# A change to a kernel

A Trainium2 kernel in raw Bass. Each change is traced through the code before it is run; then its result is given, and at the end why.

## The inputs

From the reference program:

~~~python
kernel_name = 'mk_gnn_resnorm_d2_gnn_r8_3ee653'
~~~

The reference program's inputs, by name, type and shape:

~~~text
x: float32 [6250, 64]
src: int32 [200000]
dst: int32 [200000]
edge_type_32: int32 [200000]
edge_weight: float32 [200000]
L0_gnn_weight: float32 [4, 64, 64]
L0_gnn_w_comp: float32 [32, 4]
L0_gnn_bias: float32 [64]
L1_gnn_W: float32 [64, 64]
L1_gnn_b: float32 [64]
~~~

## The kernel

This version passes the check below. Parts that the changes do not touch are left out, as marked.

~~~python
import concourse.bass as bass
from concourse import mybir
from contextlib import ExitStack
N = 6250
E = 200000
D = 64
R = 32
B = 4
P = 128
CH = 8
U = 3
WIN = 44
CHUNKS = -(-E // P)
ITERS = CHUNKS // (CH * U)
# ... lines 15 to 21 left out
TILES = -(-N // P)
WB = 107
NPAD = TILES * P + max(WIN, WB)
BATCH_TILES = (7, 7, 7, 7, 7, 6, 4, 4)
BATCHES = len(BATCH_TILES)
BATCH = max(BATCH_TILES)
FIRST_TILE = [sum(BATCH_TILES[:b]) for b in range(BATCHES + 1)]
HALF = B // 2
EXTRA = -(-N // WIN)
DENSE = U * CH
# ... lines 32 to 34 left out
DENSE_CHUNKS = ITERS * DENSE
SPREAD = 7
LANE = P // QUAD
LEAST = 91
BLK = TILES * WB
KEYS = TILES * SPREAD
REACH = SPREAD - 1
OWN = SPREAD - 2
OVER = 4
DENSE_OF = [range(s * CH, s * CH + CH) for s in range(U)]
PAIRS = DENSE // 2
NODES_OF = [OWN] * (DENSE - 1) + [SPREAD]
# ... lines 47 to 49 left out
FIRST_APPLIED = TURNED_AT[0]
FIRST_REGULAR = 5
FIRST_STEPS = FIRST_REGULAR * U
# ... lines 53 to 58 stand in the diff
OPEN = (8, 18, 27, 36, 46, 54, 59)
QUOTA = {1: (1, 1, 1), 2: (1, 1, 1), 3: (2, 1, 2), 4: (3, 2, 2), 5: (3, 3, 3), 6: (3, 3, 3)}
AHEAD_FROM = 5
SLOT = BATCH * P
EARLY_SLOTS = (TILES - BATCH_TILES[-1]) * P // SLOT
FREED_BY = [min(b for b in range(BATCHES) if FIRST_TILE[b + 1] * P >= (v + 1) * SLOT) for v in range(EARLY_SLOTS)]
# ... lines 65 to 76 left out
def tiles_done(b):
    return FIRST_TILE[batches_done(b)]
# ... lines 79 to 89 left out
def plan_visits():
    steps, waiting = {}, []
    for i in range(ITERS):
        last = max([e for e in QUOTA if TURNED_AT[e] + 2 <= i], default=0)
# ... lines 94 to 101 left out
    late, joined = waiting[:LATE[-1]], [b for b, _, _, _ in waiting[LATE[-1]:]]
# ... lines 103 to 114 left out
REST_AT = len(UNITS) - len(REST)
LATE_AT = BEGUN[-1]
UNIT_WORDS = [(FIRST_TILE[end] - FIRST_TILE[k] + bool(with_partial)) * WB for _, k, end, with_partial in UNITS]
# ... lines 118 to 124 stand in the diff
TAKE_AFTER = [n + 1 for n in TRANSFORM_AFTER]
BEGIN_AFTER = [min(n + 1, len(REST) - 1) for n in TAKE_AFTER]
NORM_AFTER = [min(n + 2, len(REST) - 1) for n in TAKE_AFTER]
# ... lines 128 to 131 left out
assert 0 < TAIL <= CH and FIRST_TILE[-1] == TILES and GROUPS <= 2 * P
assert len(TURNED_AT) == BATCHES - 1 and sum(n for _, n in KEY_PIECES) == ITERS
assert (B * SPREAD) <= LANE and TAIL <= QUAD and N - 1 + WB <= NPAD
LAST = N - (TILES - 1) * P
def gnn_two_layers(nc, x, src, dst, etype, eweight, w0, w_comp, bias0, w1, bias1, out):
# ... lines 137 to 144 left out
    table = nc.dram_tensor("x1_table", (TILES * P, D), f32, kind="Internal").ap()
# ... lines 146 to 148 left out
    SRC, DST, TYPE, WEIGHT = range(4)
    COLUMN = {SRC: 0, DST: 1, WEIGHT: 2}
    ctx = ExitStack()
    with ctx:
        def sb(name, shape, dt=f32):
            return ctx.enter_context(nc.sbuf_tensor(name, shape, dt))
        def pb(name, shape):
            return ctx.enter_context(nc.psum_tensor(name, shape, f32))
        def sem(name):
            return ctx.enter_context(nc.semaphore(name))
# ... lines 159 to 169 left out
        over_top = sb("over_top", [P, 8])
        over_ok = sb("over_ok", [P, OVER])
        over_chunk = sb("over_chunk", [1, OVER], i32)
# ... lines 173 to 178 stand in the diff
        edges = sb("edges", [P, 3, CHUNKS])
        sources, dests, weights = (edges[:, COLUMN[a], :] for a in (SRC, DST, WEIGHT))
        idx = sb("idx", [P, U, CH], i32)
        gathered_rows = sb("gathered_rows", [P, U, CH, D + 4])
        y_room = gathered_rows[:, 1, :, :].rearrange("p c f -> p (c f)")[:, 0:BATCH * D].rearrange("p (t f) -> p t f", f=D)
# ... lines 184 to 200 left out
        LO_WORDS, NODE_WORDS, KEY_WORDS = 3 * PAIRS * P, PAIRS * KEYS, DENSE_CHUNKS // 2
# ... lines 202 to 205 left out
        hi_key, lo_key, node_key = (first_room[:, at:at + KEY_WORDS].bitcast(f16).rearrange("p (i j) -> p i j", j=DENSE)
                                    for at in key_words_at[0:3])
# ... lines 208 to 213 stand in the diff
        w_words = first_room[:, key_words_at[3]:key_words_at[3] + 3 * KEY_WORDS].bitcast(i32).rearrange("p (i v) -> p i v", i=ITERS)
        setup_at = [0]
# ... lines 216 to 227 left out
        over_mask, chunk_number, over, over_number = (setup_words(2 * CH).rearrange("p (h c) -> p h c", h=2) for _ in range(4))
        over_count = setup_words(2)
        row_third, row_in_third = setup_words(1), setup_words(1)
        lo_of, hi_of, first_of, next_of = (setup_words(2 * CH).rearrange("p (h c) -> p h c", h=2) for _ in range(4))
# ... lines 232 to 237 left out
        carry_hot = sb("carry_hot", [P, PAIRS, TILES, 2], bf16)
# ... lines 239 to 260 left out
        x_nodes = sb("x_nodes", [P, TILES, D + 1])
# ... lines 262 to 308 left out
        inv_deg = sb("inv_deg", [P, TILES])
        deg_scratch = sb("deg_scratch", [P, TILES])
        types_ps = pb("types_ps", [P, 512])
        coefs_ps = pb("coefs_ps", [P, 512])
        turn_ps = [types_ps, coefs_ps]
        partial_ps = coefs_ps[:, 64:64 + WB]
# ... lines 315 to 318 left out
        key_iota = key_words.bitcast(f16).rearrange("p (v t) -> p v t", t=2)
# ... lines 320 to 325 left out
        node_ps = pb("node_ps", [P, 512])
        visit_ps = [coefs_ps[:, at:at + WB] for at in (176, 284, 392)]
        dense_ps = [pb("dense_ps", [P, 512]), node_ps, types_ps, sums_ps[2]]
# ... lines 329 to 334 stand in the diff
        params_loaded = sem("params_loaded")
        dst_loaded = sem("dst_loaded")
        consts_ready = sem("consts_ready")
# ... lines 338 to 367 left out
        coefs_ready = sem("coefs_ready")
        hits_ready = sem("hits_ready")
        coefs_weighted = sem("coefs_weighted")
# ... lines 371 to 394 left out
        x1_stored = sem("x1_stored")
# ... lines 396 to 403 left out
        rows_read = sem("rows_read")
# ... lines 405 to 433 left out
        over_step = sem("over_step")
        overs_known = sem("overs_known")
        overs_spread = sem("overs_spread")
        overs_read = sem("overs_read")
        no_node_zeroed = sem("no_node_zeroed")
# ... lines 439 to 444 stand in the diff
        N_PARAMS = 4 + 2 + 1 + 5 + 2
        WHOLE = 16 * CH
        PER_PASS = [ITERS * WHOLE + (16 * TAIL if s == 0 else 0) for s in range(U)]
        FREE = 2 * U + 1
# ... lines 449 to 452 left out
        TYPE_TURNS = (ITERS + 1) // 2
        ALL_HOTS = DENSE_CHUNKS + FREE_HOTS
# ... lines 455 to 460 stand in the diff
        def slot_is_free(step):
            return step + FREE - (U - 1)
        def load_passes(engine):
            engine.wait_ge(passes_ready, 1)
            return engine.value_load(n_passes[0:1, 0:1], min_val=1, max_val=EXTRA + 1)
        def load_early(engine):
            engine.wait_ge(early_ready, 1)
            return engine.value_load(early_flag[0:1, 0:1], min_val=0, max_val=1)
        def turned_before(h):
            return sum(at < h for at in TURNED_AT)
        def tiles_of(b):
            return slice(FIRST_TILE[b], FIRST_TILE[b + 1])
        def nodes_of(b):
            return slice(FIRST_TILE[b] * P, FIRST_TILE[b + 1] * P)
        def norm_of(b):
            return next((n, of) for n, of in enumerate(NORMS_OF_Y) if b in of)
        def stats_at(layer, b):
            return norm_of(b)[1].index(b) * BATCH if layer else 0
        def norm_columns(layer, n):
            return slice(0, BATCH * len(NORMS_OF_Y[n]) if layer else BATCH)
        def halves_of(b):
            middle = (BATCH_TILES[b] + 1) // 2
            return (0, middle), (middle, BATCH_TILES[b])
        def even(n):
            return [(0, n - n % 16), (n - n % 16, n)]
        def load_rows(queue, a):
            to = edge_rows[:, COLUMN[a], :, :] if a == WEIGHT else edge_rows[:, COLUMN[a], :, :].bitcast(i32)
# ... lines 488 to 490 left out
            for t0, t1 in zip(cuts, cuts[1:]):
                loaded = first_rows_loaded if (a, t0) == (SRC, 0) else rows_loaded[a]
                queue.dma_start(to[:, t0:t1, :], rows[t0 * P:t1 * P, :].rearrange("(t p) e -> p t e", p=P)).then_inc(loaded, 16)
            queue.wait_ge(room_zeroed, 1)
            for p0, p1 in even(LEFT):
                queue.dma_start(to[p0:p1, BLOCKS - 1, :], rows[whole + p0:whole + p1, :]).then_inc(rows_loaded[a], 16)
        def load_unit(queue, u):
# ... lines 498 to 510 left out
            queue.dma_start(slots[v][:, 0:(FIRST_TILE[end] - FIRST_TILE[k]) * WB],
                         block_table[b * P:(b + 1) * P, FIRST_TILE[k] * WB:FIRST_TILE[end] * WB]).then_inc(unit_loaded[v], 16)
# ... lines 513 to 516 left out
        def _(sp):
# ... lines 518 to 538 left out
            sp.dma_start(x_nodes[:, 0:TILES - 1, 0:D], x[0:(TILES - 1) * P, :].rearrange("(t p) f -> p t f", p=P)).then_inc(x_loaded, 16)
            for p0, p1 in even(LAST):
                sp.dma_start(x_nodes[p0:p1, TILES - 1, 0:D], x[(TILES - 1) * P + p0:(TILES - 1) * P + p1, :]).then_inc(x_loaded, 16)
            for r in range(2):
                sp.sem_inc(blocks_stored[r], 16)
                sp.sem_inc(partials_stored[r], 16 * FIRST_PARTIAL[r])
# ... lines 545 to 549 left out
            def fetch_rows(i):
# ... lines 551 to 554 left out
                if v == 0 and n:
                    sp.wait_ge(rows_read, FETCHED[n - 1] * U + U + FREE)
                first = sum(FETCHED_ROWS[:v])
                for r in range(first, first + FETCHED_ROWS[v], REGISTERS):
                    end = min(r + REGISTERS, first + FETCHED_ROWS[v])
                    _, found = nc.values_load_multi_w_load_instructions(
                        listed_rows[n:n + 1, r:end], engines=[mybir.EngineType.SP], min_val=0, max_val=(N - 1) * D * 4,
                        skip_runtime_bounds_check_because="sources are rows of x, as the reference takes them")
                    for p, at in zip(range(r, end), found):
                        sp.dma_start(fetched_rows[p:p + 1, :].bitcast(u8), x_bytes[:, bass.ds(at, D * 4)]).then_inc(rows_fetched[n % 2], 16)
# ... lines 565 to 572 left out
            def load_last_types(k, r):
# ... lines 574 to 576 left out
                sp.sem_inc(types_loaded[r], TYPE_LOADS - 16 * TAIL)
            def store_block(b, h):
                done = tiles_done(h)
                sp.wait_ge(chunk_copied, b * DENSE + DENSE + FREE_BANKS)
                sp.dma_start(block_table[bass.ds(b * P, P), done * WB:BLK],
                             blocks_out[:, h % 2, done:TILES, :].rearrange("p h w -> p (h w)")).then_inc(blocks_stored[h % 2], 16)
            def store_partial(b, h):
                sp.wait_ge(partial_taken, b + 1)
                sp.dma_start(partial_table[bass.ds(b * P, P), :], partials[:, h % 2, :]).then_inc(partials_stored[h % 2], 16)
# ... lines 586 to 611 left out
            with sp.If(early == 0):
# ... lines 613 to 620 left out
                sp.sem_inc(room_free, 1)
            sp.wait_ge(y_normed, BATCHES)
            sp.dma_start(out[FIRST_TILE[-2] * P:(TILES - 1) * P, :].rearrange("(t p) f -> p t f", p=P),
                         h_nodes[:, FIRST_TILE[-2]:TILES - 1, :]).then_inc(y_stored, 16)
            for p0, p1 in even(LAST):
                sp.dma_start(out[(TILES - 1) * P + p0:(TILES - 1) * P + p1, :], h_nodes[p0:p1, TILES - 1, :]).then_inc(y_stored, 16)
            sp.wait_ge(y_stored, 16 * (BATCHES + 2))
        @block.gpsimd
        def _(pool):
# ... lines 630 to 648 left out
            nc.gpsimd.memset(gathered_rows[:, :, :, D:D + 1], 1.0).then_inc(consts_ready, 1)
            nc.gpsimd.iota(key_iota_f, pattern=[[1, KEYS], [0, 2]], base=0, channel_multiplier=0,
                           allow_small_or_imprecise_dtypes=True).then_inc(consts_ready, 1)
            def gather_group(step, s, chunks, rows):
                pool.wait_ge(idx_ready, step + 1)
                pool.sem_inc(gathers_begun, 1)
# ... lines 655 to 660 left out
            pool.sem_inc(counts_reset, 1)
# ... lines 662 to 677 left out
            def reset_counts(kk):
                pool.wait_ge(group_summed, kk * STEPS + FREE)
                pool.sem_inc(gathers_begun, 1)
                pool.inc_swdge_sem(rows_gathered, PER_PASS, mode="sub")
                pool.drain().then_inc(counts_reset, 1)
            def gather_all(layer, k):
                step0 = (k + passes if layer else k) * STEPS
                rows = table[:, :] if layer else x[:, :]
# ... lines 686 to 701 left out
            def preset(b):
                ts = tiles_of(b)
                pool.wait_ge(x1_normed, b + 1)
                nc.gpsimd.tensor_tensor(h_nodes[:, ts, :], x_nodes[:, ts, 0:D], bias1_bc[:, :].unsqueeze(1).to_broadcast([P, BATCH_TILES[b], D]),
                                        ALU.add).then_inc(y_preset, 1)
            pool.wait_ge(params_loaded, 16 * N_PARAMS)
# ... lines 708 to 721 stand in the diff
            with pool.If(early == 0):
                pool.wait_ge(room_free, 1)
                for b in range(BATCHES):
                    preset(b)
                pool.wait_ge(x1_stored, 16 * BATCHES)
# ... lines 727 to 729 left out
        def _(act):
            load_rows(act, SRC)
            rows = edge_rows[:, SRC, :, :]
            def take_sources(m):
# ... lines 734 to 736 left out
                nc.scalar.copy(sources[:, t * P:t * P + n], turn_ps[m % 2][:, 0:n]).then_inc(sources_ready, 1)
            def index_group(done, step, g, s, chunks, count):
                act.wait_ge(done, slot_is_free(step))
                nc.scalar.copy(idx[:, s, 0:chunks], sources[:, bass.ds(g * CH, chunks)]).then_inc(idx_ready, count)
# ... lines 741 to 744 left out
            for s in range(U):
                index_group(rows_read, s, s, s, CH, 1)
# ... lines 747 to 764 left out
            def take_turned(a, to, taken):
                for m in range(TURNS):
# ... lines 767 to 770 left out
                    nc.scalar.copy(to[:, t * P:t * P + n], turn_ps[at % 2][:, 0:n]).then_inc(taken, 1)
# ... lines 772 to 785 left out
            def copy_part(step, q, count):
                act.wait_ge(rows_read, step + 1 + FREE)
                act.wait_ge(group_summed, step - 1 + FREE)
                nc.scalar.copy(parts[:, q, :, :], parts_ps[:, 0:QUADS * D].rearrange("p (k f) -> p k f", f=D)).then_inc(part_copied, count)
            def take_root(layer, b):
                act.wait_ge(var_ready, layer * BATCHES + b + 1)
                of = norm_columns(layer, b)
                nc.scalar.activation(std[:, of], var_eps[:, of], ACT.Sqrt).then_inc(std_ready, 1)
# ... lines 794 to 797 left out
            def store_x1(b):
                act.wait_ge(x1_normed, b + 1)
                act.dma_start(table[nodes_of(b), :].rearrange("(t p) f -> p t f", p=P),
                              x_nodes[:, tiles_of(b), 0:D]).then_inc(x1_stored, 16)
            def clear_upper(b):
                act.wait_ge(nodes_out, b + 1)
                nc.scalar.copy(acc1[D:P, nodes_of(b)], zero[D:P, 0:1].to_broadcast([P - D, BATCH_TILES[b] * P])).then_inc(upper_cleared, 1)
# ... lines 805 to 820 left out
            def begin_block(b, u, h):
# ... lines 822 to 825 left out
                nc.scalar.copy(blocks_out[:, h % 2, :, LEAST:WB], zero[:, 0:1].unsqueeze(2).to_broadcast([P, TILES, WB - LEAST])).then_inc(tail_zeroed, 1)
            def offsets_of(b, s):
                _, found = nc.values_load_multi_w_load_instructions(
                    offsets[0:1, b, DENSE_OF[s].start:DENSE_OF[s].stop], engines=[mybir.EngineType.Activation], min_val=0, max_val=WB - SPREAD,
                    skip_runtime_bounds_check_because="take_starts limits every offset to 0 to WB - SPREAD")
                return found
            def copy_chunk(b, h, j, offset):
# ... lines 833 to 838 left out
                nc.scalar.copy(blocks_out[:, h % 2, :, bass.ds(offset, nodes)],
                               dense_ps[j % 4][:, 0:nodes * TILES].rearrange("p (w h) -> p h w", h=TILES)).then_inc(chunk_copied, 1)
# ... lines 841 to 843 left out
            with act.If(early == 1):
                def index(step):
                    if step < ITERS * U:
                        index_group(rows_read, step, step, step % U, CH, 1)
                    else:
                        index_group(rows_read, step, step, 0, TAIL, U)
# ... lines 850 to 929 left out
        def _(pe):
            pe.sem_inc(group_summed, FREE)
            pe.sem_inc(rows_read, FREE)
            pe.sem_inc(dense_summed, FREE_HOTS)
            pe.sem_inc(block_applied, FIRST_APPLIED)
# ... lines 935 to 981 left out
            for n, (bank, (i0, i1)) in enumerate(zip(START_BANKS, START_ITERS)):
# ... lines 983 to 986 left out
                nc.tensor.matmul(bank[:, 0:(i1 - i0) * DENSE], ident[:, 0:1].to_broadcast([P, P]),
                                 dests[:, i0 * DENSE:i1 * DENSE], start=True, stop=True).then_inc(starts_spread, 1)
            nc.tensor.matmul(window_ps[:, 508:508 + TAIL], ident[:, 0:1].to_broadcast([P, P]),
                             dests[:, DENSE_CHUNKS:CHUNKS], start=True, stop=True).then_inc(starts_spread, 1)
# ... lines 991 to 1007 left out
            def sum_chunk(b, h, j):
# ... lines 1009 to 1022 left out
                if j < DENSE - 1:
                    pe.wait_ge(chunk_copied, n + 1)
                    for w in range(3):
                        nc.tensor.matmul(seam, lo_hot[:, w, j // 2, :, j % 2], carry_hot[:, j // 2, :, j % 2],
                                         start=(w == 0), stop=(w == 2), skip_group_check=True)
            def sum_parts(step, s, q, use, chunks, count, fetched=None, part=None):
                first, end = part or (0, chunks)
                pe.wait_ge(rows_gathered[s], use)
                if fetched is not None and end == chunks:
# ... lines 1032 to 1034 left out
                for c in range(first, end):
                    lane, k = c % QUAD * LANE, c // QUAD
                    rows = fetched_rows[:, :] if fetched is not None and c == chunks - 1 else gathered_rows[:, s, c, 0:D]
                    last = nc.tensor.matmul(parts_ps[lane:lane + LANE, D * k:D * k + D], chunk_factors[:, q, c, :],
                                            rows, start=True, stop=True)
                if end == chunks:
                    last.then_inc(rows_read, count)
            def place_parts(step, q, chunks, count, part=None):
# ... lines 1043 to 1045 left out
                pe.wait_ge(window_added, step + FREE)
# ... lines 1047 to 1049 left out
                                                places[:, q, k, HALF * h:HALF * h + HALF, :].rearrange("p b w -> p (b w)"),
                                                start=(k == 0), stop=(k == quads - 1))
                if k == quads - 1:
                    last.then_inc(group_summed, count)
# ... lines 1054 to 1063 stand in the diff
                for c in range(TAIL):
                    last = nc.tensor.matmul(tail_sums, gathered_rows[:, 0, c, 1:D + 1], tail_factors[:, c, :],
                                            start=(c == 0), stop=(c == TAIL - 1))
                last.then_inc(tail_summed, 1)
            def sum_group(layer, step, s, q, use, chunks, count):
# ... lines 1069 to 1071 left out
                for j in range(chunks):
                    if layer == 0:
                        for h in range(2):
                            last = nc.tensor.matmul(sums_ps[s][D * h:D * h + D, 0:HALF * WIN], gathered_rows[:, s, j, 0:D],
                                                    factors[:, q, j, HALF * h:HALF * h + HALF, :].rearrange("p b w -> p (b w)"),
                                                    start=(j == 0), stop=(j == chunks - 1))
                    else:
                        last = nc.tensor.matmul(sums_ps[s][0:D + 1, 0:WIN], gathered_rows[:, s, j, 0:D + 1],
# ... lines 1080 to 1084 left out
            def apply_block(b, h):
                done = tiles_done(h)
# ... lines 1087 to 1094 left out
            def transform(layer, b, bank):
                for t in range(BATCH_TILES[b]):
                    cols = slice((FIRST_TILE[b] + t) * P, (FIRST_TILE[b] + t + 1) * P)
                    if layer == 0:
                        to = bank[:, t * D:(t + 1) * D]
# ... lines 1100 to 1130 left out
            def transform_near(b):
                bank = y_ps[b % 2]
                if b == 0:
                    pe.wait_ge(self_added, 2 * BATCHES)
                    pe.wait_ge(over_added, OVER)
# ... lines 1136 to 1146 left out
            with pe.If(early == 1):
# ... lines 1148 to 1182 left out
                for i in range(FIRST_REGULAR, ITERS):
# ... lines 1184 to 1186 left out
                    for s in range(U):
# ... lines 1188 to 1194 left out
                        if turns is not None and s == 1:
                            pe.wait_ge(nodes_read, turns + 1)
                        if turned is not None and s == 2:
# ... lines 1198 to 1211 left out
                            pe.wait_ge(partial_taken, i)
                        if s == 1 and tiles_done(i - 1):
                            apply_block(i - 1, i - 1)
                        for u in range(BEGUN[step], BEGUN[step + 1]):
                            sum_unit_of_block(u, visit_ps[u - BEGUN[step]])
                        if mixed:
# ... lines 1218 to 1223 stand in the diff
                        if turned is not None and s > 0:
                            turn_x1(turned, s - 1, parts_ps, 1)
# ... lines 1226 to 1245 left out
                pe.wait_ge(window_added, ALL_SUMMED)
# ... lines 1247 to 1262 left out
            with pe.If(early == 0):
                pe.wait_ge(starts_copied, 1)
                with pe.Fori(0, passes) as k:
                    pe.wait_ge(counts_reset, k + 1)
                    pe.sem_inc(passes_begun, 1)
# ... lines 1268 to 1273 left out
                pe.wait_ge(window_added, passes * STEPS + FREE)
# ... lines 1275 to 1283 left out
                with pe.Fori(0, passes) as k:
                    kk = k + passes
                    pe.wait_ge(counts_reset, kk + 1)
                    pe.sem_inc(passes_begun, 1)
# ... lines 1288 to 1291 left out
                pe.wait_ge(window_added, passes * 2 * STEPS + FREE)
# ... lines 1293 to 1297 left out
        def _(dve):
# ... lines 1299 to 1307 left out
            dve.sem_inc(window_added, FREE)
            dve.sem_inc(chunk_copied, FREE_BANKS)
            dve.sem_inc(hots_ready, 1)
            dve.sem_inc(place_ready, 1)
            dve.sem_inc(part_copied, 1)
            dve.sem_inc(types_hot, FREE_TYPES)
            dve.sem_inc(partial_taken, FIRST_APPLIED)
            dve.sem_inc(coefs_weighted, 1)
            dve.sem_inc(factors_ready, 1)
# ... lines 1317 to 1380 left out
            nc.vector.scalar_tensor_tensor(tests[:, :, 3, :], next_of[:, :, :], most - REACH, first_of[:, :, :], ALU.add, ALU.subtract).then_inc(over_step, 1)
            nc.vector.scalar_tensor_tensor(tests[:, :, 4, :], first_of[:, :, :], most + 1.0, next_of[:, :, :], ALU.add, ALU.subtract).then_inc(test_step, 1)
            dve.wait_ge(over_step, 1)
            nc.vector.scalar_tensor_tensor(over, tests[:, :, 3, :], float(OWN), over_mask, ALU.is_gt, ALU.mult).then_inc(over_step, 1)
            dve.wait_ge(over_step, 2)
            nc.vector.tensor_reduce(over_count, over, AX.X, ALU.add).then_inc(over_step, 1)
            dve.wait_ge(over_step, 3)
# ... lines 1388 to 1394 left out
            nc.vector.tensor_scalar(worst[:, :], worst[:, :], most, float(OVER + 1), ALU.is_gt, ALU.mult).then_inc(test_step, 1)
            dve.wait_ge(test_step, 6)
            nc.vector.tensor_tensor(worst[:, :], worst[:, :], over_count, ALU.add).then_inc(firsts_ready, 1)
            nc.vector.tensor_tensor(over_number, over, chunk_number, ALU.mult).then_inc(over_step, 1)
            dve.wait_ge(over_step, 4)
# ... lines 1400 to 1450 left out
            nc.vector.tensor_scalar(bounds[:, 3:4], bounds[:, 1:2], float(LEAST - SPREAD), None, ALU.is_lt).then_inc(early_step, 1)
# ... lines 1452 to 1473 left out
            nc.vector.tensor_scalar(over_ok[:, :], over_top[:, 0:OVER], 0.0, None, ALU.is_gt).then_inc(over_step, 1)
            nc.vector.tensor_scalar(over_chunk[:, :], over_top[0:1, 0:OVER], -1.0, 0.0, ALU.add, ALU.max).then_inc(over_step, 1)
# ... lines 1476 to 1489 left out
            def take_starts():
# ... lines 1491 to 1494 left out
                nc.vector.tensor_scalar(offsets[:, :, :], start_room, 0.0, float(WB - SPREAD), ALU.max, ALU.min).then_inc(offsets_ready, 1)
            def make_keys(piece):
# ... lines 1497 to 1499 left out
                source, local, weight = (of_chunks[:, COLUMN[a], :, :] for a in (SRC, DST, WEIGHT))
                begin = starts[:, its, :]
                hi, rest, to_next = key_room[0][:, 0:n, :], key_room[1][:, 0:n, :], key_room[2][:, 0:n, 0:DENSE - 1]
                done = piece * KEY_STEPS
                at = [0]
                def step(instruction):
                    at[0] += 1
                    instruction.then_inc(key_step, 1)
                    dve.wait_ge(key_step, done + at[0])
                if done:
                    dve.wait_ge(key_step, done)
# ... lines 1511 to 1523 left out
            def make_hots(b, s):
# ... lines 1525 to 1541 left out
                nc.vector.tensor_tensor(lo_hot[:, 2, q0:q1, :, :], compared(P), keys(lo_key, P), ALU.is_equal).then_inc(lo_hots_ready, 1)
# ... lines 1543 to 1553 left out
            def compare_types(k, use, r, s, chunks, count):
                halves, rows = -(-chunks // 4), min(chunks, 4) * R
                dve.wait_ge(types_loaded[r], (k * TYPE_TURNS + use + 1) * TYPE_LOADS)
                nc.vector.tensor_tensor(type_hot[0:rows, s, 0:halves, :], type_rows[0:rows, r, 2 * s:2 * s + halves, :],
                                        type_of_row[0:rows, :].unsqueeze(2).to_broadcast([rows, halves, P]),
                                        ALU.is_equal).then_inc(types_hot, count)
            def weigh_parts(step, g, q, chunks, count):
# ... lines 1561 to 1563 left out
                nc.vector.tensor_copy(key_now.unsqueeze(2), window_keys[:, :, bass.ds(g, 1)]).then_inc(key_taken, count)
                dve.wait_ge(factors_ready, step + 1)
                nc.vector.tensor_tensor(chunk_hits[:, 0:chunks, :], chunk_iota.unsqueeze(1).to_broadcast(spread),
                                        dests[:, cols].unsqueeze(2).to_broadcast(spread), ALU.is_equal).then_inc(hits_ready, count)
# ... lines 1568 to 1572 left out
                dve.wait_ge(rows_read, step - 1 + FREE)
# ... lines 1574 to 1580 left out
                dve.wait_ge(group_summed, step - 1 + FREE)
                dve.wait_ge(key_taken, step + 1)
                quads = -(-chunks // QUAD)
                nc.vector.tensor_tensor(places[:, q, 0:quads, :, :].rearrange("p k b w -> p k (b w)"),
                                        window_row[:, :, :].rearrange("p b w -> p (b w)").unsqueeze(1).to_broadcast([P, quads, B * WIN]),
                                        key_now[:, 0:quads].unsqueeze(2).to_broadcast([P, quads, B * WIN]),
                                        ALU.is_equal).then_inc(place_ready, count)
            def weigh(layer, step, g, q, chunks, count):
                cols = bass.ds(g * CH, chunks)
                dve.wait_ge(factors_ready, step + 1)
                nc.vector.tensor_tensor(hits[:, 0:chunks, :], win_iota.unsqueeze(1).to_broadcast([P, chunks, WIN]),
                                        local_dst[:, cols].unsqueeze(2).to_broadcast([P, chunks, WIN]),
                                        ALU.is_equal).then_inc(hits_ready, count)
                dve.wait_ge(group_summed, step + FREE)
# ... lines 1595 to 1611 left out
            def add_window(layer, step, g, s, count):
                node = dve.value_load(base_int[0:1, bass.ds(g, 1)], min_val=0, max_val=N)
                dve.wait_ge(group_summed, step + 1 + FREE)
                dve.wait_ge(window_added, step + FREE)
# ... lines 1616 to 1623 left out
            def first_windows(done):
                whole = (GROUPS - 1) * CH
                nc.vector.tensor_copy(base[:, :], first_base[0:1, :]).then_inc(done, 1)
                nc.vector.tensor_copy(base_int[:, :], first_base[0:1, :]).then_inc(done, 1)
                nc.vector.tensor_tensor(local_dst[:, 0:whole].rearrange("p (g c) -> p g c", c=CH),
                                        dests[:, 0:whole].rearrange("p (g c) -> p g c", c=CH),
                                        first_base[:, 0:GROUPS - 1].unsqueeze(2).to_broadcast([P, GROUPS - 1, CH]),
                                        ALU.subtract).then_inc(done, 1)
                nc.vector.tensor_tensor(local_dst[:, whole:CHUNKS], dests[:, whole:CHUNKS],
                                        first_base[:, GROUPS - 1:GROUPS].to_broadcast([P, TAIL]),
                                        ALU.subtract).then_inc(done, 1)
            def move_windows(done, k):
                dve.wait_ge(done, k * 3 + 4)
                nc.vector.tensor_scalar(base[:, :], base[:, :], float(WIN), float(N), ALU.add, ALU.min).then_inc(done, 1)
                nc.vector.tensor_scalar(local_dst[:, :], local_dst[:, :], float(WIN), None, ALU.subtract).then_inc(done, 1)
                dve.wait_ge(done, k * 3 + 6)
                nc.vector.tensor_copy(base_int[:, :], base[:, :]).then_inc(done, 1)
# ... lines 1641 to 1651 left out
            def begin_norm(layer, b):
                step = norm_step_of(layer, b)
                of = norm_columns(layer, b)
# ... lines 1655 to 1661 left out
                nc.vector.tensor_tensor(var_eps[:, of], var_eps[:, of], half_diff[:, of], ALU.add).then_inc(var_ready, 1)
            def end_norm(layer, b):
                step = norm_step_of(layer, b)
                of = norm_columns(layer, b)
# ... lines 1666 to 1673 left out
                if b < (len(NORMS_OF_Y) if layer else BATCHES) - 1:
                    step(nc.vector.scalar_tensor_tensor(neg_mean_rstd[:, of], mean[:, of], -1.0, rstd[:, of], ALU.mult, ALU.mult), 11)
                    dve.sem_inc(norm_ready, 1)
# ... lines 1677 to 1688 left out
            def take_x1(b, bank):
# ... lines 1690 to 1697 left out
                nc.vector.tensor_tensor(x_nodes[:, ts, 0:D], x_nodes[:, ts, 0:D], above, ALU.add).then_inc(x1_step, 1)
                dve.wait_ge(x1_step, 2 * b + 2)
                take_stats(0, b)
            def invert_degs(to, degs, scratch, done):
                nc.vector.tensor_scalar(scratch, degs, TINY, None, ALU.max).then_inc(deg_step, 1)
                dve.wait_ge(deg_step, done + 1)
                nc.vector.reciprocal(scratch, scratch).then_inc(deg_step, 1)
                dve.wait_ge(deg_step, done + 2)
                nc.vector.scalar_tensor_tensor(to, degs, 0.0, scratch, ALU.is_gt, ALU.mult).then_inc(deg_step, 1)
                dve.wait_ge(deg_step, done + 3)
# ... lines 1708 to 1717 left out
            def begin_norm_of_y(b):
                dve.wait_ge(h_step, b + 1)
                take_stats(1, b)
                n, of = norm_of(b)
                if b == of[-1]:
                    begin_norm(1, n)
            def end_norm_of_y(b):
                n, of = norm_of(b)
                if b == of[-1]:
                    end_norm(1, n)
            with dve.If(early == 1):
# ... lines 1729 to 1739 left out
                for step in range(FIRST_STEPS):
# ... lines 1741 to 1750 left out
                    if step == U:
                        dve.wait_ge(rows_listed, 16)
                        nc.vector.tensor_scalar(listed_rows, listed_rows, float(D * 4), None, ALU.mult).then_inc(bytes_listed, 1)
                    if step in FIRST_KEYS_AT:
                        make_keys(FIRST_KEYS_AT.index(step))
# ... lines 1756 to 1759 left out
                def read_nodes(blocks):
                    _, nodes = nc.values_load_multi_w_load_instructions(
                        base_int[0:1, blocks[0] * U:blocks[-1] * U + 1:U], engines=[mybir.EngineType.DVE], min_val=0, max_val=N,
                        skip_runtime_bounds_check_because="a window begins at the least of some destinations, which lie in 0 to N - 1")
# ... lines 1764 to 1773 left out
                def add_unit(u, of, node):
                    dve.wait_ge(unit_read, u + 1)
                    settled = u - 1 if u and abs(UNITS[u][0] - UNITS[u - 1][0]) > 1 else u
# ... lines 1777 to 1797 stand in the diff
                        skip_runtime_bounds_check_because="a node of a listed chunk is one of N, and the first chunk's first stands where none is listed")
                    dve.wait_ge(self_added, 2 * BATCHES)
                    dve.wait_ge(upper_cleared, BATCHES)
                    dve.wait_ge(over_summed, 1)
                    dve.wait_ge(unit_added, u)
                    for m, node in enumerate(nodes):
                        if m:
                            dve.wait_ge(over_added, m)
                        nc.vector.tensor_tensor(acc1[0:D, bass.ds(node, 1)], acc1[0:D, bass.ds(node, 1)], over_sums[:, m:m + 1],
                                                ALU.add).then_inc(over_added, 1)
                def add_tail(u):
                    node = dve.value_load(base_int[0:1, ITERS * U:ITERS * U + 1], min_val=0, max_val=N)
                    dve.wait_ge(tail_summed, 1)
                    dve.wait_ge(over_added, OVER)
                    dve.wait_ge(unit_added, u)
                    nc.vector.tensor_tensor(acc1[0:D, bass.ds(node, WIN)], acc1[0:D, bass.ds(node, WIN)], tail_sums,
# ... lines 1814 to 1821 left out
                for i in range(FIRST_REGULAR, ITERS):
                    turns = TURNED_AT.index(i) if i in TURNED_AT else None
                    turned = TURNED_AT.index(i - 1) if i - 1 in TURNED_AT else None
                    taken = turned_before(i - 1)
                    for s in range(U):
                        step = i * U + s
                        if s == 1 and turns is not None:
                            take_x1(turns, parts_ps)
                        types(i, i // 2, i, s)
                        back(*divmod(step - U, U))
                        front(*divmod(step - 1, U), (step - 1) % 2)
                        if taken and s == 1:
                            dve.wait_ge(self_added, 2 * taken)
                            dve.wait_ge(upper_cleared, taken)
                        take_of(step - 1)
                        if s == 0 and turned is not None:
                            end_norm(0, turned)
                        if s < U - 1:
                            make_hots(i, s + 1)
                        elif i < ITERS - 1:
                            make_hots(i + 1, 0)
                        if s == 0 and turns is not None:
                            add_bias(turns)
                        if s == 0 and i == ITERS - 1:
                            add_bias(BATCHES - 1)
                        if step >= KEPT_FROM:
# ... lines 1848 to 1855 stand in the diff
                back(ITERS - 1, 0)
                front(ITERS - 1, U - 1, 0)
                take_of(ITERS * U - 1)
                weigh_parts(ITERS * U, ITERS * U, 1, TAIL, U)
                take_partial(ITERS - 1, ITERS - 1)
                for c in range(TAIL):
                    last = nc.vector.tensor_scalar(tail_factors[:, c, :], win_iota, tail_local[:, c:c + 1],
                                                   weights[:, DENSE_CHUNKS + c:DENSE_CHUNKS + c + 1], ALU.is_equal, ALU.mult)
# ... lines 1864 to 1881 left out
                for u in range(late[5] + 4, len(UNITS)):
# ... lines 1883 to 1888 left out
                    if n == OVER_AT + 1:
                        dve.wait_ge(over_added, OVER)
# ... lines 1891 to 1975 left out
~~~

## The check

Each version is built for the chip and then run in the instruction-level simulator with its race detector on. The run must end, and the outputs must be finite and agree with the reference within bounds. A version can fail by a data race, a semaphore race, a deadlock, NaN or inf, wrong values, a read of memory that it has not written, or a refusal by the build. The simulator fills memory that was never written with NaN and refuses most reads of bytes that still belong to an earlier tile.

## Change 1, to the kernel above

~~~diff
--- before.py
+++ after.py
@@ -53,6 +53,7 @@
 TWO_HOTS = (5, 8, 12)
 FIRST_KEYS_AT = (2, 4, 10)
 LATER_KEYS_AT = (12, 21, 30, 40, 49)
+LISTED_AT = (51, 53, 55, 57)
 KEY_PIECES = [(0, 1), (1, 4), (5, 10)] + [(15 + 10 * m, 10) for m in range(5)]
 MOST_KEYS = 10
 CHECKED_AT = TURNED_AT[-1]
@@ -118,7 +119,7 @@
 LATE_SLOT = max(UNIT_WORDS[LATE_AT:])
 SLOTS = 27
 COMPLETES = [max(n for n, (b, _, _, _) in enumerate(REST) if b < at) for at in TURNED_AT]
-OVER_AT = 26
+OVER_AT = 8
 TAIL_AT = 40
 KEPT_AT = {0: (40, 48), 10: (48, 56), 20: (56, 65)}
 TRANSFORM_AFTER = [max(n + 1, OVER_AT + 5 * b + 2) for b, n in enumerate(COMPLETES)]
@@ -173,6 +174,8 @@
         over_node = sb("over_node", [1, OVER], i32)
         over_idx = sb("over_idx", [P, OVER], i32)
         over_weights = sb("over_weights", [P, OVER])
+        over_early = sb("over_early", [P, OVER])
+        over_rows = sb("over_rows", [P, BATCH_TILES[-1], OVER])
         n_passes = sb("n_passes", [1, 1], i32)
         next_first = sb("next_first", [P, 2, 4], i32)
         worst = sb("worst", [P, 2])
@@ -208,6 +211,8 @@
         starts = sb("starts", [P, ITERS, DENSE], mybir.dt.int16)
         key_room = [sb(f"key_room{q}", [P, MOST_KEYS, DENSE]) for q in range(3)]
         last_offsets = key_room[0][0:1, :, :].rearrange("p i j -> p (i j)")[:, 0:ITERS]
+        over_lo = key_room[1][:, :, :].rearrange("p i j -> p (i j)")[:, 0:P]
+        over_hi = key_room[2][:, :, :].rearrange("p i j -> p (i j)")[:, 0:BATCH_TILES[-1]]
         tail_factors = key_room[0][:, :, :].rearrange("p i j -> p (i j)")[:, 0:TAIL * WIN].rearrange("p (c w) -> p c w", w=WIN)
         w_parts = first_room[:, key_words_at[3]:key_words_at[3] + 3 * KEY_WORDS].bitcast(bf16)
         w_part = w_parts.rearrange("p (i w j) -> p i w j", w=3, j=DENSE)
@@ -329,6 +334,7 @@
         window_ps, parts_ps = sums_ps[0], sums_ps[1]
         over_ps = sums_ps[2]
         over_sums = coefs_ps[0:D, 0:OVER]
+        over_rows_ps = coefs_ps[:, 500:500 + BATCH_TILES[-1]]
         tail_sums = partial_ps[0:D, 0:WIN]
         y_ps = [window_ps, parts_ps]
         x_loaded = sem("x_loaded")
@@ -439,6 +445,7 @@
         over_weighed = sem("over_weighed")
         over_gathered = sem("over_gathered")
         over_summed = sem("over_summed")
+        over_placed = sem("over_placed")
         over_added = sem("over_added")
         y_stored = sem("y_stored")
         block = ctx.enter_context(nc.Block())
@@ -455,6 +462,8 @@
         ALL_COPIED = DENSE_CHUNKS + FREE_BANKS
         ALL_SUMMED = STEPS + FREE
         KEY_STEPS = 10
+        OVER_FIRST = 6
+        OVER_STEPS = 5
         FIRST_PARTIAL = [next(b // 2 for b in range(FIRST_APPLIED, ITERS) if b % 2 == r) for r in range(2)]
         START_ITERS = [(i0, min(i0 + 512 // DENSE, ITERS)) for i0 in range(0, ITERS, 512 // DENSE)]
         START_BANKS = [dense_ps[0][:, :], node_ps[:, :], parts_ps[:, :], window_ps[:, 400:512]]
@@ -708,14 +717,17 @@
             with pool.If(early == 1):
                 pool.wait_ge(blocks_stored[0], 16 * ((ITERS + 1) // 2) + 16)
                 pool.wait_ge(block_applied, ITERS)
-                for b in range(BATCHES):
+                for b in range(BATCHES - 1):
                     preset(b)
-                pool.wait_ge(x1_stored, 16 * BATCHES)
-                pool.wait_ge(rows_read, ALL_SUMMED)
+                pool.wait_ge(x1_stored, 16 * (BATCHES - 1))
+                pool.wait_ge(rows_read, ITERS * U + FREE)
                 pool.wait_ge(over_weighed, 1)
                 for m in range(OVER):
                     pool.indirect_dma_start(gathered_rows[:, 2, m, 0:D], None, table[:, :],
                                             bass.IndirectOffsetOnAxis(ap=over_idx[:, m:m + 1], axis=0)).then_inc(over_gathered, 16)
+                preset(BATCHES - 1)
+                pool.wait_ge(x1_stored, 16 * BATCHES)
+                pool.wait_ge(rows_read, ALL_SUMMED)
                 for c in range(TAIL):
                     pool.indirect_dma_start(gathered_rows[:, 0, c, 0:D], None, table[:, :],
                                             bass.IndirectOffsetOnAxis(ap=idx[:, 0, c:c + 1], axis=0)).then_inc(tail_gathered, 16)
@@ -1054,10 +1066,16 @@
             def sum_over():
                 pe.wait_ge(over_gathered, 16 * OVER)
                 pe.wait_ge(over_weighed, 1)
+                for t in range(BATCH_TILES[-1]):
+                    nc.tensor.matmul(over_sums, x_nodes[:, FIRST_TILE[-2] + t, 1:D + 1], over_rows[:, t, :],
+                                     start=(t == 0), stop=False, skip_group_check=True)
                 for m in range(OVER):
-                    last = nc.tensor.matmul(over_sums[:, m:m + 1], gathered_rows[:, 2, m, 1:D + 1], over_weights[:, m:m + 1],
-                                            start=True, stop=True)
+                    last = nc.tensor.matmul(over_sums[:, m:m + 1], gathered_rows[:, 2, m, 1:D + 1], over_early[:, m:m + 1],
+                                            start=False, stop=True, skip_group_check=True)
                 last.then_inc(over_summed, 1)
+            def place_over(m):
+                pe.wait_ge(over_step, OVER_FIRST + (m + 1) * OVER_STEPS)
+                nc.tensor.matmul(over_rows_ps, over_lo, over_hi, start=True, stop=True).then_inc(over_placed, 1)
             def sum_tail():
                 pe.wait_ge(tail_gathered, 16 * TAIL)
                 pe.wait_ge(tail_weighed, 1)
@@ -1218,6 +1236,8 @@
                             look_up_coefs(step, s, CH, 1, [1])
                         else:
                             look_up(i, s)
+                        if s == 2 and i in LISTED_AT:
+                            place_over(LISTED_AT.index(i))
                         if turns is not None and s == 0:
                             pe.wait_ge(window_added, (i - 1) * U + 1 + FREE)
                             transform(0, turns, parts_ps)
@@ -1777,21 +1797,33 @@
                     if settled > 0:
                         dve.wait_ge(unit_added, settled)
                     nc.vector.tensor_tensor(acc1[:, bass.ds(node, WB)], acc1[:, bass.ds(node, WB)], of, ALU.add).then_inc(unit_added, 1)
-                def list_over():
-                    dve.wait_ge(over_step, 6)
-                    _, chunks = nc.values_load_multi_w_load_instructions(
-                        over_chunk[0:1, 0:OVER], engines=[mybir.EngineType.DVE], min_val=0, max_val=DENSE_CHUNKS - 1,
-                        skip_runtime_bounds_check_because="a chunk's number is one of 1 to DENSE_CHUNKS, or 0 where none is listed")
-                    all_starts = starts[:, :, :].rearrange("p i j -> p (i j)")
-                    for m, c in enumerate(chunks):
-                        at = bass.ds(c, 1)
-                        nc.vector.tensor_scalar(over_weights[:, m:m + 1], dests[:, at], float(OWN), over_ok[:, m:m + 1],
-                                                ALU.is_equal, ALU.mult).then_inc(over_step, 1)
-                        nc.vector.tensor_copy(over_idx[:, m:m + 1], sources[:, at])
-                        nc.vector.tensor_scalar(over_node[:, m:m + 1], all_starts[0:1, at], float(OWN), None, ALU.add)
-                        dve.wait_ge(over_step, 7 + m)
-                        last = nc.vector.tensor_tensor(over_weights[:, m:m + 1], over_weights[:, m:m + 1], weights[:, at], ALU.mult)
-                    last.then_inc(over_weighed, 1)
+                def list_over(m):
+                    done = OVER_FIRST + m * OVER_STEPS
+                    dve.wait_ge(over_step, done)
+                    chunk = dve.value_load(over_chunk[0:1, m:m + 1], min_val=0, max_val=DENSE_CHUNKS - 1)
+                    at = bass.ds(chunk, 1)
+                    all_starts, lo_keys, node_keys = (of[:, :, :].rearrange("p i j -> p (i j)") for of in (starts, lo_key, node_key))
+                    early_nodes = float(FIRST_TILE[-2] * P)
+                    own = OWN * TILES + FIRST_TILE[-2]
+                    weight = over_weights[:, m:m + 1]
+                    nc.vector.tensor_scalar(weight, dests[:, at], float(OWN), over_ok[:, m:m + 1],
+                                            ALU.is_equal, ALU.mult).then_inc(over_step, 1)
+                    nc.vector.scalar_tensor_tensor(over_idx[:, m:m + 1], sources[:, at], early_nodes, sources[:, at], ALU.is_lt, ALU.mult)
+                    nc.vector.tensor_scalar(over_node[:, m:m + 1], all_starts[0:1, at], float(OWN), None, ALU.add)
+                    nc.vector.tensor_tensor(over_hi, key_iota[:, own:own + BATCH_TILES[-1], 0],
+                                            node_keys[:, at].to_broadcast([P, BATCH_TILES[-1]]), ALU.is_equal)
+                    nc.vector.tensor_tensor(over_lo, key_iota[:, 0:P, 0], lo_keys[:, at].to_broadcast([P, P]), ALU.is_equal).then_inc(over_step, 1)
+                    dve.wait_ge(over_step, done + 1)
+                    nc.vector.tensor_tensor(weight, weight, weights[:, at], ALU.mult).then_inc(over_step, 1)
+                    dve.wait_ge(over_step, done + 3)
+                    last = nc.vector.scalar_tensor_tensor(over_early[:, m:m + 1], sources[:, at], early_nodes, weight, ALU.is_lt, ALU.mult)
+                    last.then_inc(over_step, 1)
+                    if m == OVER - 1:
+                        dve.sem_inc(over_weighed, 1)
+                    nc.vector.tensor_scalar(over_lo, over_lo, weight, None, ALU.mult).then_inc(over_step, 1)
+                def keep_over(m):
+                    dve.wait_ge(over_placed, m + 1)
+                    nc.vector.tensor_copy(over_rows[:, :, m], over_rows_ps)
                 def add_over(u):
                     _, nodes = nc.values_load_multi_w_load_instructions(
                         over_node[0:1, 0:OVER], engines=[mybir.EngineType.DVE], min_val=0, max_val=N + SPREAD,
@@ -1848,8 +1880,10 @@
                             keep_nodes((step - KEPT_FROM) * KEPT, (step - KEPT_FROM) * KEPT + KEPT)
                         if s == 1 and turns is not None:
                             begin_norm(0, turns)
-                        if i == FIRST_REGULAR + 1 and s == 0:
-                            list_over()
+                        if s == 0 and i in LISTED_AT:
+                            list_over(LISTED_AT.index(i))
+                        if s == 0 and i - 1 in LISTED_AT:
+                            keep_over(LISTED_AT.index(i - 1))
                         if s == 1 and i in LATER_KEYS_AT:
                             make_keys(len(FIRST_KEYS_AT) + LATER_KEYS_AT.index(i))
                 compare_types(0, ITERS // 2, 1, 0, TAIL, U)
~~~

### Trace

1. The diff in order.
 - `LISTED_AT = (51, 53, 55, 57)` is new, and `OVER_AT` goes from 26 to 8. This moves `TRANSFORM_AFTER` and the lists derived from it.
 - New SBUF: `over_early` [P,4] and `over_rows` [P,4,4].
 - `over_lo` aliases `key_room[1]` (128 words) and `over_hi` aliases `key_room[2]` (4 words).
 - `over_rows_ps` is `coefs_ps[:, 500:504]`.
 - New semaphore `over_placed`; constants `OVER_FIRST = 6` and `OVER_STEPS = 5`.
 - Pool: presets 0 to 6, `x1_stored` 16*7, `rows_read` `ITERS * U + FREE`, the over gathers, then preset 7, `x1_stored` 16*8, `rows_read` `ALL_SUMMED`, the tail gathers.
 - PE: `sum_over` starts with four matmuls over `x_nodes`. `place_over(m)` is new.
 - DVE: `list_over` is split per m and moved to i = 51, 53, 55, 57, with `keep_over` at i = 52, 54, 56, 58.

2. Constants. CHUNKS = 1563, ITERS = 65, TILES = 49, `FIRST_TILE[-2]` = 45, and the last batch has 4 tiles, so `early_nodes` = 5760. `own` = 5*49 + 45 = 290, and the slice ends at 294, inside KEYS = 343. `over_lo` needs 128 of the 240 words of `key_room[1]`. The visit regions end at 392 + 107 = 499, so columns 500 to 503 overlap none of them. The two new SBUF tensors hold 80 bytes per partition.

3. Does the `over_step` count match? The printed setup increments and `dve.wait_ge(over_step, 6)` in the old code give 6 as the starting count. `list_over(m)` increments after the first weight, after `over_lo`, after the product, after `over_early` and after the scaled `over_lo`: five.
 - m=0: done=6. The wait for 7 covers the weight before the product. The wait for 9 covers `over_lo` and the product before `over_early` and the scaling. The end is 11, which `place_over(0)` awaits as 6+5.
 - m=1: runs from 11 to 16.
 - m=3: starts at 21 and ends at 26; `place_over(3)` waits for 26. The counts agree.

4. Can `over_lo` or `over_hi` be overwritten while PE reads them? `keep_over(0)` at i=52 waits for `over_placed` 1, and `list_over(1)` follows at i=53. Matmul m is complete before refill m+1. For PSUM, `place_over(1)` waits for 16, which DVE reaches only after the copy of m=0 in its FIFO. The last pair is list at 57, keep at 58. No cycle: PE at i=57, s=2 needs DVE's i=57, s=0 work, and DVE at i=58 needs PE's i=57.

5. Is `key_room` still needed by the key builder? The last piece is made at i=49, and its `step` helper waits after each step. Pieces cover 1+4+10+5*10 = 65 iterations, so `lo_key` and `node_key` hold every dense chunk by i=51. The room's other printed aliases, `last_offsets` and `tail_factors`, lie in `key_room[0]`. The inner lines of `make_keys` are left out.

6. `dve.sem_inc(over_weighed, 1)` is a sequencer increment, and the Trainium skill's PSUM page says such an increment is no completion signal for work still in flight. What does it publish? Pool needs `over_idx`, written before the `over_lo` whose increment DVE awaited through done+3 = 24. So the indices are complete. PE needs `over_early` for m=3, which may still be running at that point. PE has, however, already waited for 26 in `place_over(3)` at i=57, before `sum_over` after the loop. That closes it.

7. `sum_over` arithmetic. The first matmul has start=True over all four columns and the other three tiles add. The four column matmuls then use start=False and find their bits set. No other group is issued between them. `x_nodes[:, 45+t, 1:D+1]` as stationary is [P,64], rhs is [P,4] and the output is `coefs_ps[0:64, 0:4]`: legal shapes, all f32. A source of 5760 or more gets index 0 and early weight 0, while its share comes through `over_rows`; a smaller source misses `over_hi` and keeps its weight. Each edge is counted once. The order of `x_nodes` batch 7 and of its last column before `sum_over` rests on lines left out.

8. Slot 2 reuse. The last regular step is 194, in s=2, so the wait of 195 + 7 on `rows_read` covers it. The tail uses slot 0 and still waits for `ALL_SUMMED`. Fine.

9. Now `pool.wait_ge(x1_stored, 16 * (BATCHES - 1))`, value 112. Who increments? `store_x1(b)` on the ACT queue, 16 per DMA on one semaphore, for b=0 to 7: a total of 128. The old wait took the whole total, so only full completion could meet it. Could store 7 be in flight when 112 is awaited? Its only printed gate is `act.wait_ge(x1_normed, b + 1)`, i.e. 8. Nothing printed makes ACT wait for store 6 to land or for Pool to pass its wait. The Trainium skill's DMA page states that two DMAs in flight on one semaphore can fill each other's count, since up to 16 engines finish independently, and that completion is not FIFO per issuing engine. With stores 0 to 5 at 96, and if no left-out line orders stores 6 and 7, some increments of store 6 and some of store 7 can make 112 while rows of batch 6 are still unwritten.

10. Is that closed by a later gate? Pool then waits for `rows_read` 202 and `over_weighed`; nothing printed makes either depend on a store. Preset 6 needs `x1_normed` 7, which is before store 6 in cause, not after it. Preset 7 now comes after the gathers, and Pool has no part in holding back store 7. The surrounding kernel separates semaphores for some DMAs that overlap (`blocks_stored[h % 2]`, `rows_fetched[n % 2]`, `first_rows_loaded`); `x1_stored` stays single. The question stays open against the change.

11. A second place on the same line: the over gather names `table[:, :]`, and store 7 writes rows 5760 to 6249 with no order between them. The indices are masked to rows below 5760, so actual bytes do not meet; an accounting by whole operand would call it a race. It comes after the wait of step 9.

12. Operands. `over_idx` takes two SBUF reads at the same partitions. `to_broadcast` on [P,1] keys is plain. The f16 key at an odd element is 2-byte aligned, which is legal. `over_rows_ps` is f32, read by VectorE.

13. Weighing. Counts, masks and buffer reuse hold. The partial wait for 112 on a semaphore that an eighth DMA, unordered on the printed lines, also increments is the first fault met. The possible DRAM race on `table` follows it. The forecast is a semaphore race, with some room for a pass if an unseen ACT line orders the last two stores.

Verdict before the run: it fails with a semaphore race (chance of passing: 32 in 100).

### Result

The version failed with a data race.

~~~text
PsumBankConflict: PSUM bank conflict (core 0): DVE READ(coefs_ps) and the earlier PE WRITE(coefs_ps) both use PSUM bank 1, partitions 0-31, and nothing orders them: the earlier instruction is PE instruction #11885 and engine DVE is only synchronized with PE instructions through #11884.
Prior Instruction I-39355 :  PE Matmult wait:S[over_step]>=11 out=[dt.float32@coefs_ps_set+500:[[512, 128], [1, 4]]] in=[dt.float32@key_room2_set:[[240, 128], [1, 4]], dt.float32@key_room1_set:[[240, 128], [1, 128]]] start_tensor_calc=True stop_tensor_calc=True tile_size=(128, 128) tile_position=(0, 0)  update:S[over_placed]++1
Current Instruction I-53845 : DVE TensorTensor wait:S[coefs_ready]>=156 out=[dt.float32@dve_ps_set+420:[[512, 128], [1, 32]]] in=[dt.float32@coefs_ps_set:[[512, 128], [1, 32]], dt.float32@edges_set+4366:[[4689, 128], [1, 8], [0, 4]]] op=AluOpType.mult  update:S[coefs_weighted]++1
~~~

## Trying a fix

DVE's coefficient read (`coefs_ps` columns 0-31, `coefs_ready>=156`) meets PE's `place_over(0)` write at column 500. Disjoint columns still share bank 1. At i=51, s=2, step 155, look-up #11884 likely publishes count 156; #11885, which the change put behind it, is uncovered. `place_over` must precede the look-up, after earlier DVE reads: `coefs_weighted` starts at 1, so `step + 1` covers step 154, and `BEGUN[step]` its units. The same slip faces `keep_over`: it reads after `front` and `take_of` have released the bank to PE's next writes. Reading before `front`, after `coefs_ready` reaches `step`, holds the bank. Separately, step 9's possible x1_stored race is closed by making store 7 wait for the first seven stores; Pool's preset order stays.

~~~diff
--- before.py
+++ after.py
@@ -810,4 +810,6 @@
             def store_x1(b):
                 act.wait_ge(x1_normed, b + 1)
+                if b == BATCHES - 1:
+                    act.wait_ge(x1_stored, 16 * b)
                 act.dma_start(table[nodes_of(b), :].rearrange("(t p) f -> p t f", p=P),
                               x_nodes[:, tiles_of(b), 0:D]).then_inc(x1_stored, 16)
@@ -1233,10 +1235,12 @@
                         for u in range(BEGUN[step], BEGUN[step + 1]):
                             sum_unit_of_block(u, visit_ps[u - BEGUN[step]])
+                        if s == 2 and i in LISTED_AT:
+                            pe.wait_ge(coefs_weighted, step + 1)
+                            pe.wait_ge(unit_added, BEGUN[step])
+                            place_over(LISTED_AT.index(i))
                         if mixed:
                             look_up_coefs(step, s, CH, 1, [1])
                         else:
                             look_up(i, s)
-                        if s == 2 and i in LISTED_AT:
-                            place_over(LISTED_AT.index(i))
                         if turns is not None and s == 0:
                             pe.wait_ge(window_added, (i - 1) * U + 1 + FREE)
@@ -1862,4 +1866,7 @@
                         types(i, i // 2, i, s)
                         back(*divmod(step - U, U))
+                        if s == 0 and i - 1 in LISTED_AT:
+                            dve.wait_ge(coefs_ready, step)
+                            keep_over(LISTED_AT.index(i - 1))
                         front(*divmod(step - 1, U), (step - 1) % 2)
                         if taken and s == 1:
@@ -1883,6 +1890,4 @@
                         if s == 0 and i in LISTED_AT:
                             list_over(LISTED_AT.index(i))
-                        if s == 0 and i - 1 in LISTED_AT:
-                            keep_over(LISTED_AT.index(i - 1))
                         if s == 1 and i in LATER_KEYS_AT:
                             make_keys(len(FIRST_KEYS_AT) + LATER_KEYS_AT.index(i))
~~~

The look-up's `coefs_ready` now covers the placement, and the copy finishes before `coefs_weighted` frees the bank for the next step. The waits name earlier work, so no cycle is seen. Store 7's increments follow the 112 counted ones. Left-out lines could use different unit counts, and the whole-table gather beside store 7 or a bank hazard in the late phase may still appear. A pass is somewhat more likely than not. Chance of passing: 60 in 100.

The patched version passed the check.

The run confirms the new places of `place_over` and `keep_over` together with the added waits; no hunk was run alone, and the patched version was not run on a chip. It cures the bank conflict. Moving `place_over` was not the only way, as "must precede" suggests: a DVE wait on `over_placed` ahead of the coefficient read would also order the reported pair. That `coefs_weighted` and `unit_added` count as assumed, and that `take_of` releases the bank, are guesses at left-out lines; those two waits may repeat existing order. No run reported an x1_stored race or a conflict at `keep_over`'s old place.

## Why change 1 failed

The rule is on the Trainium skill's PSUM page: two engines may not be in one bank and quadrant at once, and different columns do not help. That page measured a TensorE write against a VectorE read raising `PSUM_COLLISION` and returning wrong data, so a chip can be harmed too. Before the change no `place_over` write followed the lookup, whose semaphore ordered DVE's read.

The trace in hindsight. Step 2's "so columns 500 to 503 overlap none of them" is true of the visit regions, but it compared columns where the bank decides. Step 4 left out the bank's other users, weighing `over_rows_ps` only against `keep_over` and the next `place_over`. Step 13's "buffer reuse hold" therefore does not hold for the PSUM bank, and its forecast of a semaphore race named the wrong fault. No step looked at the lookup directly above `place_over`.

Steps 9 and 10 raised the partial wait on `x1_stored`, and step 13 ranked it first. On the printed lines that concern stays open: nothing printed orders store 7's increments after Pool's wait or after the counted ones. The first run stopped at the bank conflict, and the patched version adds a wait.

Step 11's possible conflict on `table[:, :]` was not reported: the patched version keeps that operand and passes. Its row range is wrong: `nodes_of` takes whole tiles, so store 7 writes rows 5760 to 6271, not to 6249; the masked indices still miss them. The `over_step` counts in step 3 hold.

To carry over. When a new instruction uses spare columns of a PSUM bank that another engine also reads or writes, check it by bank and quadrant: each such access must be ordered before the new one or after it. A semaphore raised by the matmul just before a new write does not put a read after that write.
